# A change to a kernel

A Trainium2 kernel in raw Bass. Each change is traced through the code before it is run; then its result is given, and at the end why.

## The kernel

This version passes the check below.

~~~python
from contextlib import ExitStack
import concourse.bass as bass
from concourse import mybir
F32 = mybir.dt.float32
I32 = mybir.dt.int32
ALU = mybir.AluOpType
ACT = mybir.ActivationFunctionType
P = 128
QUAD = 32
PER_GRAM = P // QUAD
def dlrm_tower_kernel(nc, bottom, ids, tables, w1, b1, w2, b2, w3, out):
    B, FEAT = ids.shape
    D = bottom.shape[1]
    N1, N2 = w1.shape[1], w2.shape[1]
    CHUNKS = B // P
    COLS = FEAT - 1
    TILES = -(-COLS // PER_GRAM)
    LAST_ROWS = (COLS - (TILES - 1) * PER_GRAM) * QUAD
    QUADS = -(-FEAT // 4)
    GROUPS = P // PER_GRAM
    GSTEP = 128
    PER_EVAC = 8
    EVACS = GROUPS // PER_EVAC
    K1 = N1 // P
    PAIR_ROWS = FEAT * (FEAT - 1) // 2
    def quad(q):
        return range(4 * q, min(4 * q + 4, FEAT))
    with ExitStack() as ctx:
        def sb(name, shape, dt=F32):
            return ctx.enter_context(nc.sbuf_tensor(name, shape, dt))
        def ps(name, shape):
            return ctx.enter_context(nc.psum_tensor(name, shape, F32))
        def sem(name):
            return ctx.enter_context(nc.semaphore(name))
        ids_sb = sb("ids_sb", [P, CHUNKS * FEAT], I32)
        rows = sb("rows", [P, CHUNKS, FEAT, D])
        ET = sb("ET", [P, 2, P, QUAD])
        Z = sb("Z", [P, 2, TILES, P])
        W1Z = sb("W1Z", [P, TILES, N1])
        W1A = sb("W1A", [P, N1])
        W1B = sb("W1B", [P, N1])
        W2S = sb("W2S", [P, K1, N2])
        W3S = sb("W3S", [P, N2])
        b1_sb = sb("b1_sb", [1, N1])
        b2_sb = sb("b2_sb", [1, N2])
        ones = sb("ones", [1, P])
        ident = sb("ident", [P, P])
        bot = sb("bot", [P, CHUNKS, D])
        botT = sb("botT", [P, CHUNKS, P])
        H1 = sb("H1", [P, N1])
        H1T = sb("H1T", [P, K1, P])
        prod = sb("prod", [P, N2])
        y = sb("y", [P, CHUNKS])
        pT = [ps(f"pT{i}", [P, 4 * P]) for i in range(2)]
        pG = [ps(f"pG{i}", [P, PER_EVAC * GSTEP]) for i in range(2)]
        pH = ps("pH", [P, N1])
        pF = ps("pF", [P, N2])
        ids_in = sem("ids_in")
        bot_in = sem("bot_in")
        weights_in = sem("weights_in")
        w1z_in = sem("w1z_in")
        rows_in = [[sem(f"rows_in_{c}_{q}") for q in range(QUADS)] for c in range(CHUNKS)]
        ident_zero = sem("ident_zero")
        ident_done = sem("ident_done")
        consts_done = sem("consts_done")
        pads_done = sem("pads_done")
        w1z_zeroed = sem("w1z_zeroed")
        bot_transposed = sem("bot_transposed")
        bot_moved = sem("bot_moved")
        transposed = sem("transposed")
        et_act = sem("et_act")
        et_dve = sem("et_dve")
        grams = sem("grams")
        z_act = sem("z_act")
        z_dve = sem("z_dve")
        dense1 = sem("dense1")
        h1_done = sem("h1_done")
        h1_transposed = sem("h1_transposed")
        h1t_done = sem("h1t_done")
        dense2 = sem("dense2")
        y_done = sem("y_done")
        out_done = sem("out_done")
        block = ctx.enter_context(nc.Block())
        quads_of = {0: [q for q in range(QUADS) if q % 2 == 0], 1: [q for q in range(QUADS) if q % 2]}
        def quads_moved(c, q, side):
            return c * len(quads_of[side]) + sum(x <= q for x in quads_of[side])
        @block.sync
        def _(sp):
            sp.dma_start(ids_sb[:, :], ids.rearrange("(p c) f -> p (c f)", c=CHUNKS)).then_inc(ids_in, 16)
            sp.dma_start(bot[:, :, :], bottom.rearrange("(p c) d -> p c d", c=CHUNKS)).then_inc(bot_in, 16)
            sp.dma_start(W1A[:, :], w1[0:D, :]).then_inc(weights_in, 16)
            sp.dma_start(W1B[:, :], w1[D + PAIR_ROWS:D + PAIR_ROWS + D, :]).then_inc(weights_in, 16)
            sp.dma_start(b1_sb[:, :], b1.rearrange("(a n) -> a n", a=1)).then_inc(weights_in, 16)
            sp.dma_start(b2_sb[:, :], b2.rearrange("(a n) -> a n", a=1)).then_inc(weights_in, 16)
            sp.dma_start(W2S[:, :, :], w2.rearrange("(k p) n -> p k n", p=P)).then_inc(weights_in, 16)
            sp.dma_start(W3S[:, :], w3.rearrange("n a -> a n").to_broadcast([P, N2])).then_inc(weights_in, 16)
            sp.wait_ge(w1z_zeroed, 1)
            for f in range(1, FEAT):
                t, r = divmod(f - 1, PER_GRAM)
                at = D + f * (f - 1) // 2
                sp.dma_start(W1Z[QUAD * r:QUAD * r + f, t, :], w1[at:at + f, :]).then_inc(w1z_in, 16)
            sp.wait_ge(y_done, CHUNKS)
            sp.dma_start(out.rearrange("(p c) a -> p (c a)", c=CHUNKS), y[:, :]).then_inc(out_done, 16)
            sp.wait_ge(out_done, 16)
        @block.gpsimd
        def _(pool):
            pool.wait_ge(ids_in, 16)
            for c in range(CHUNKS):
                for f in range(FEAT):
                    pool.indirect_dma_start(
                        out=rows[:, c, f, :], out_offset=None, in_=tables[f][:, :],
                        in_offset=bass.IndirectOffsetOnAxis(ap=ids_sb[:, c * FEAT + f:c * FEAT + f + 1], axis=0),
                    ).then_inc(rows_in[c][f // 4], 16)
                if c == 0:
                    pool.wait_ge(ident_zero, 1)
                    pool.affine_select(out=ident[:, :], in_=ident[:, :], compare_op=ALU.not_equal, fill=1.0,
                                       base=0, pattern=[[-1, P]], channel_multiplier=1).then_inc(ident_done, 1)
        def move_rows(engine_copy, eng, c, q, moved):
            eng.wait_ge(transposed, c * QUADS + q + 1)
            n = len(quad(q))
            engine_copy(ET[:, c % 2, :, 4 * q:4 * q + n].rearrange("d p f -> d f p"),
                        pT[(c * QUADS + q) % 2][:, 0:n * P].rearrange("d (f p) -> d f p", p=P)).then_inc(moved, 1)
        def move_gram(engine_copy, eng, c, u, half, moved):
            eng.wait_ge(grams, c * EVACS + u + 1)
            if c >= 2 and u == 0:
                eng.wait_ge(dense1, c - 1)
            src = pG[(c * EVACS + u) % 2][:, :].rearrange("m (j n) -> m j n", n=GSTEP)
            for s in (2 * half, 2 * half + 1):
                for r in range(PER_GRAM):
                    cols = range(r, COLS, PER_GRAM)
                    last = engine_copy(
                        Z[QUAD * r:QUAD * r + QUAD, c % 2, 0:len(cols), u * PER_EVAC * PER_GRAM + s:(u + 1) * PER_EVAC * PER_GRAM:PER_GRAM],
                        src[QUAD * s:QUAD * s + QUAD, :, COLS * s + r:COLS * s + COLS:PER_GRAM].rearrange("m j t -> m t j"))
            last.then_inc(moved, 1)
        @block.scalar
        def _(act):
            for c in range(CHUNKS):
                for q in quads_of[1]:
                    if c >= 2 and q == 1:
                        act.wait_ge(grams, (c - 1) * EVACS)
                    move_rows(nc.scalar.copy, act, c, q, et_act)
                for u in range(EVACS):
                    move_gram(nc.scalar.copy, act, c, u, 1, z_act)
                act.wait_ge(dense1, c + 1)
                if c:
                    act.wait_ge(h1_transposed, c)
                nc.scalar.activation(H1[:, :], pH[:, :], ACT.Relu).then_inc(h1_done, 1)
        @block.vector
        def _(dve):
            nc.vector.memset(ident[:, :], 0.0).then_inc(ident_zero, 1)
            nc.vector.memset(ones[:, :], 1.0).then_inc(consts_done, 1)
            nc.vector.memset(ET[:, :, :, FEAT:QUAD], 0.0).then_inc(pads_done, 1)
            nc.vector.memset(W1Z[:, :, :], 0.0).then_inc(w1z_zeroed, 1)
            dve.wait_ge(bot_transposed, 1)
            nc.vector.tensor_copy(botT[:, :, :].rearrange("d c p -> d (c p)"), pT[1][:, :]).then_inc(bot_moved, 1)
            for c in range(CHUNKS):
                for q in quads_of[0]:
                    if c >= 2 and q == 0:
                        dve.wait_ge(grams, (c - 1) * EVACS)
                    move_rows(nc.vector.tensor_copy, dve, c, q, et_dve)
                for u in range(EVACS):
                    move_gram(nc.vector.tensor_copy, dve, c, u, 0, z_dve)
                dve.wait_ge(h1_transposed, c + 1)
                nc.vector.tensor_copy(H1T[:, :, :].rearrange("n k p -> n (k p)"), pH[:, :]).then_inc(h1t_done, 1)
                dve.wait_ge(dense2, c + 1)
                if c == 0:
                    dve.wait_ge(weights_in, 6 * 16)
                nc.vector.scalar_tensor_tensor(out=prod[:, :], in0=pF[:, :], scalar=0.0, in1=W3S[:, :],
                                               op0=ALU.max, op1=ALU.mult, accum_out=y[:, c:c + 1]).then_inc(y_done, 1)
        @block.tensor
        def _(pe):
            pe.wait_ge(ident_done, 1)
            pe.wait_ge(bot_in, 16)
            for c in range(CHUNKS):
                last = nc.tensor.transpose(pT[1][:, c * P:(c + 1) * P], bot[:, c, :], ident[:, :])
            last.then_inc(bot_transposed, 1)
            for c in range(CHUNKS):
                for q in range(QUADS):
                    k = c * QUADS + q
                    pe.wait_ge(rows_in[c][q], 16 * len(quad(q)))
                    if k == 1:
                        pe.wait_ge(bot_moved, 1)
                    if k >= 2:
                        cc, qq = divmod(k - 2, QUADS)
                        side = qq % 2
                        pe.wait_ge((et_dve, et_act)[side], quads_moved(cc, qq, side))
                    for i, f in enumerate(quad(q)):
                        last = nc.tensor.transpose(pT[k % 2][:, i * P:(i + 1) * P], rows[:, c, f, :], ident[:, :])
                    last.then_inc(transposed, 1)
                if c == 0:
                    pe.wait_ge(pads_done, 1)
                pe.wait_ge(et_dve, quads_moved(c, QUADS, 0))
                pe.wait_ge(et_act, quads_moved(c, QUADS, 1))
                for u in range(EVACS):
                    k = c * EVACS + u
                    if k >= 2:
                        pe.wait_ge(z_dve, k - 1)
                        pe.wait_ge(z_act, k - 1)
                    for j in range(PER_EVAC):
                        jj = u * PER_EVAC + j
                        last = nc.tensor.matmul(pG[k % 2][:, j * GSTEP:j * GSTEP + PER_GRAM * COLS],
                                                ET[:, c % 2, PER_GRAM * jj:PER_GRAM * (jj + 1), :],
                                                ET[:, c % 2, PER_GRAM * jj:PER_GRAM * (jj + 1), 1:FEAT],
                                                start=True, stop=True)
                    last.then_inc(grams, 1)
                if c == 0:
                    pe.wait_ge(consts_done, 1)
                    pe.wait_ge(weights_in, 6 * 16)
                    pe.wait_ge(w1z_in, 16 * COLS)
                if c:
                    pe.wait_ge(h1t_done, c)
                nc.tensor.matmul(pH[:, :], ones[:, :], b1_sb[:, :], start=True, stop=False)
                nc.tensor.matmul(pH[:, :], botT[:, c, :], W1A[:, :], start=False, stop=False)
                nc.tensor.matmul(pH[:, :], botT[:, c, :], W1B[:, :], start=False, stop=False)
                pe.wait_ge(z_dve, (c + 1) * EVACS)
                pe.wait_ge(z_act, (c + 1) * EVACS)
                for t in range(TILES):
                    k = P if t < TILES - 1 else LAST_ROWS
                    last = nc.tensor.matmul(pH[:, :], Z[0:k, c % 2, t, :], W1Z[0:k, t, :], start=False,
                                            stop=t == TILES - 1)
                last.then_inc(dense1, 1)
                pe.wait_ge(h1_done, c + 1)
                for k in range(K1):
                    last = nc.tensor.transpose(pH[:, k * P:(k + 1) * P], H1[:, k * P:(k + 1) * P], ident[:, :])
                last.then_inc(h1_transposed, 1)
                if c:
                    pe.wait_ge(y_done, c)
                nc.tensor.matmul(pF[:, :], ones[:, :], b2_sb[:, :], start=True, stop=False)
                pe.wait_ge(h1t_done, c + 1)
                for k in range(K1):
                    last = nc.tensor.matmul(pF[:, :], H1T[:, k, :], W2S[:, k, :], start=False, stop=k == K1 - 1)
                last.then_inc(dense2, 1)
def kernel(**inputs):
    import numpy as np
    import concourse.bacc as bacc
    from concourse.bass_utils import run_bass_kernel_spmd
    n_tables = sum(name.startswith("tbl_") for name in inputs)
    names = ["r_bottom_mlp_out", "ids"] + [f"tbl_{i}" for i in range(n_tables)] + ["W_top1", "b_top1", "W_top2", "b_top2", "W_top3"]
    nc = bacc.Bacc("TRN2", target_bir_lowering=False, num_devices=1)
    arrays, aps = {}, {}
    for name in names:
        a = np.ascontiguousarray(inputs[name])
        arrays[f"in_{name}"] = a
        aps[name] = nc.dram_tensor(f"in_{name}", a.shape, mybir.dt.from_np(a.dtype), kind="ExternalInput").ap()
    out = nc.dram_tensor("out_y", (inputs["ids"].shape[0], 1), F32, kind="ExternalOutput").ap()
    dlrm_tower_kernel(nc, aps["r_bottom_mlp_out"], aps["ids"], [aps[f"tbl_{i}"] for i in range(n_tables)],
                      aps["W_top1"], aps["b_top1"], aps["W_top2"], aps["b_top2"], aps["W_top3"], out)
    r = run_bass_kernel_spmd(nc, [arrays], core_ids=[0])
    return r.results[0]["out_y"]
~~~

## The check

Each version is built for the chip and then run in the instruction-level simulator with its race detector on. The run must end, and the outputs must be finite and agree with the reference within bounds. A version can fail by a data race, a semaphore race, a deadlock, NaN or inf, wrong values, a read of memory that it has not written, or a refusal by the build. The simulator fills memory that was never written with NaN and refuses most reads of bytes that still belong to an earlier tile. The race detector takes semaphore waits and drains, with what follows from them, as order. Queue order serves between TensorE's matmuls and transposes, except in the row-tile case below; on another engine it does not order a compute instruction's write after an earlier compute instruction's read, whatever the distance. It also counts as data races, when nothing orders them, two engines on one PSUM bank and 32-partition quadrant, reads included; two matmuls from different row tiles of one tiling mode into one bank and quadrant; and two Pool instructions in which different Q7 cores both read or both write the same 16 partitions, the cores being counted from each operand's start partition. A wait on an engine's compute instruction covers its earlier compute instructions. Most reads of SBUF or PSUM bytes last written under another tensor's name are refused, padding included.

## Change 1, to the kernel above

~~~diff
--- before.py
+++ after.py
@@ -2,29 +2,60 @@
 import concourse.bass as bass
 from concourse import mybir
 F32 = mybir.dt.float32
+F16 = mybir.dt.float16
+BF16 = mybir.dt.bfloat16
 I32 = mybir.dt.int32
 ALU = mybir.AluOpType
 ACT = mybir.ActivationFunctionType
 P = 128
 QUAD = 32
 PER_GRAM = P // QUAD
+N_ONE_HOT = 5
+ONE_HOT_ROWS = 2048
+def plan_tables(vocab):
+    middle = sorted(range(len(vocab)), key=lambda f: (vocab[f], abs(f - len(vocab) // 2)))
+    small = [f for f in middle if vocab[f] == min(vocab) and vocab[f] % 8 == 0 and vocab[f] < ONE_HOT_ROWS]
+    one_hot = sorted(small[:N_ONE_HOT])
+    runs = []
+    for f in range(len(vocab)):
+        if f in one_hot:
+            continue
+        if runs and runs[-1][-1] == f - 1 and f % 4:
+            runs[-1].append(f)
+        else:
+            runs.append([f])
+    return one_hot, runs
 def dlrm_tower_kernel(nc, bottom, ids, tables, w1, b1, w2, b2, w3, out):
     B, FEAT = ids.shape
     D = bottom.shape[1]
     N1, N2 = w1.shape[1], w2.shape[1]
     CHUNKS = B // P
-    COLS = FEAT - 1
-    TILES = -(-COLS // PER_GRAM)
-    LAST_ROWS = (COLS - (TILES - 1) * PER_GRAM) * QUAD
-    QUADS = -(-FEAT // 4)
+    TILES = -(-FEAT // PER_GRAM)
+    LAST_ROWS = (FEAT - (TILES - 1) * PER_GRAM) * QUAD
     GROUPS = P // PER_GRAM
-    GSTEP = 128
-    PER_EVAC = 8
-    EVACS = GROUPS // PER_EVAC
     K1 = N1 // P
     PAIR_ROWS = FEAT * (FEAT - 1) // 2
-    def quad(q):
-        return range(4 * q, min(4 * q + 4, FEAT))
+    BANK = 512
+    one_hot, runs = plan_tables([t.shape[0] for t in tables])
+    RUNS = len(runs)
+    slot = {f: i for i, f in enumerate(f for run in runs for f in run)}
+    TBL_ROWS = tables[one_hot[0]].shape[0]
+    TK = 8
+    TP = TBL_ROWS // TK
+    TP16 = TP // 16 * 16
+    CUT = TILES - 2
+    stages = [[(0, TILES)] for _ in range(CHUNKS - 1)] + [[(0, CUT), (CUT, TILES)]]
+    units = []
+    for c in range(CHUNKS):
+        for t0, t1 in stages[c]:
+            step, per = (128, 8) if t1 - t0 > 2 else (32, 16)
+            units += [(c, t0, t1, step, j0, per) for j0 in range(0, GROUPS, per)]
+    def units_until(c, t1):
+        return sum((u[0], u[2]) <= (c, t1) for u in units)
+    def stage_runs(t0, t1):
+        return [i for i, run in enumerate(runs) if 4 * t0 <= run[0] < 4 * t1]
+    def runs_moved(c, i, side):
+        return c * len(range(side, RUNS, 2)) + sum(x % 2 == side for x in range(i + 1))
     with ExitStack() as ctx:
         def sb(name, shape, dt=F32):
             return ctx.enter_context(nc.sbuf_tensor(name, shape, dt))
@@ -33,38 +64,66 @@
         def sem(name):
             return ctx.enter_context(nc.semaphore(name))
         ids_sb = sb("ids_sb", [P, CHUNKS * FEAT], I32)
-        rows = sb("rows", [P, CHUNKS, FEAT, D])
-        ET = sb("ET", [P, 2, P, QUAD])
+        ids_h = sb("ids_h", [P, N_ONE_HOT, CHUNKS], F16)
+        ids_b = sb("ids_b", [P, 2, B], F16)
+        row_i = sb("row_i", [P, TK], I32)
+        row_f = sb("row_f", [P, TK])
+        tbl = sb("tbl", [P, N_ONE_HOT, TK, D])
+        part1 = sb("part1", [P, 2, TK, D], BF16)
+        part2 = sb("part2", [P, 2, TK, D], BF16)
+        part3 = sb("part3", [P, 2, TK, D], BF16)
+        rest = sb("rest", [P, 2, TK, D])
+        hot = sb("hot", [P, 2, TK, B], BF16)
+        rows = sb("rows", [P, 2, len(slot), D])
+        ET = sb("ET", [P, CHUNKS, P, QUAD])
         Z = sb("Z", [P, 2, TILES, P])
         W1Z = sb("W1Z", [P, TILES, N1])
         W1A = sb("W1A", [P, N1])
         W1B = sb("W1B", [P, N1])
+        W1AB = sb("W1AB", [P, N1])
         W2S = sb("W2S", [P, K1, N2])
         W3S = sb("W3S", [P, N2])
-        b1_sb = sb("b1_sb", [1, N1])
+        b1_sb = sb("b1_sb", [P, N1])
         b2_sb = sb("b2_sb", [1, N2])
         ones = sb("ones", [1, P])
         ident = sb("ident", [P, P])
+        ident_h = sb("ident_h", [P, P], F16)
         bot = sb("bot", [P, CHUNKS, D])
         botT = sb("botT", [P, CHUNKS, P])
         H1 = sb("H1", [P, N1])
         H1T = sb("H1T", [P, K1, P])
         prod = sb("prod", [P, N2])
         y = sb("y", [P, CHUNKS])
-        pT = [ps(f"pT{i}", [P, 4 * P]) for i in range(2)]
-        pG = [ps(f"pG{i}", [P, PER_EVAC * GSTEP]) for i in range(2)]
+        pT = [ps(f"pT{i}", [P, BANK]) for i in range(2)]
+        pG = [ps(f"pG{i}", [P, 2 * BANK]) for i in range(2)]
         pH = ps("pH", [P, N1])
         pF = ps("pF", [P, N2])
         ids_in = sem("ids_in")
+        tbl_in = [sem(f"tbl_in_{n}") for n in range(N_ONE_HOT)]
         bot_in = sem("bot_in")
+        w1ab_in = sem("w1ab_in")
         weights_in = sem("weights_in")
         w1z_in = sem("w1z_in")
-        rows_in = [[sem(f"rows_in_{c}_{q}") for q in range(QUADS)] for c in range(CHUNKS)]
+        rows_in = [[sem(f"rows_in_{c}_{i}") for i in range(RUNS)] for c in range(CHUNKS)]
         ident_zero = sem("ident_zero")
         ident_done = sem("ident_done")
-        consts_done = sem("consts_done")
+        ident_h_done = sem("ident_h_done")
+        row_i_done = sem("row_i_done")
+        row_f_done = sem("row_f_done")
+        ids_h_done = sem("ids_h_done")
+        ids_spread = sem("ids_spread")
+        ids_b_done = sem("ids_b_done")
+        part1_done = sem("part1_done")
+        part2_done = sem("part2_done")
+        part3_done = sem("part3_done")
+        rest_done = sem("rest_done")
+        hot_done = sem("hot_done")
+        looked_up = sem("looked_up")
+        lookup_moved = sem("lookup_moved")
+        ones_done = sem("ones_done")
         pads_done = sem("pads_done")
         w1z_zeroed = sem("w1z_zeroed")
+        w1ab_done = sem("w1ab_done")
         bot_transposed = sem("bot_transposed")
         bot_moved = sem("bot_moved")
         transposed = sem("transposed")
@@ -80,23 +139,26 @@
         dense2 = sem("dense2")
         y_done = sem("y_done")
         out_done = sem("out_done")
+        dve_chain = sem("dve_chain")
         block = ctx.enter_context(nc.Block())
-        quads_of = {0: [q for q in range(QUADS) if q % 2 == 0], 1: [q for q in range(QUADS) if q % 2]}
-        def quads_moved(c, q, side):
-            return c * len(quads_of[side]) + sum(x <= q for x in quads_of[side])
         @block.sync
         def _(sp):
             sp.dma_start(ids_sb[:, :], ids.rearrange("(p c) f -> p (c f)", c=CHUNKS)).then_inc(ids_in, 16)
-            sp.dma_start(bot[:, :, :], bottom.rearrange("(p c) d -> p c d", c=CHUNKS)).then_inc(bot_in, 16)
-            sp.dma_start(W1A[:, :], w1[0:D, :]).then_inc(weights_in, 16)
-            sp.dma_start(W1B[:, :], w1[D + PAIR_ROWS:D + PAIR_ROWS + D, :]).then_inc(weights_in, 16)
-            sp.dma_start(b1_sb[:, :], b1.rearrange("(a n) -> a n", a=1)).then_inc(weights_in, 16)
+            for n, f in enumerate(one_hot):
+                t = tables[f].rearrange("(p k) d -> p k d", k=TK)
+                sp.dma_start(tbl[0:TP16, n, :, :], t[0:TP16, :, :]).then_inc(tbl_in[n], 16)
+                sp.dma_start(tbl[TP16:TP, n, :, :], t[TP16:TP, :, :]).then_inc(tbl_in[n], 16)
+                if n == 0:
+                    sp.dma_start(bot[:, :, :], bottom.rearrange("(p c) d -> p c d", c=CHUNKS)).then_inc(bot_in, 16)
+            sp.dma_start(W1A[:, :], w1[0:D, :]).then_inc(w1ab_in, 16)
+            sp.dma_start(W1B[:, :], w1[D + PAIR_ROWS:D + PAIR_ROWS + D, :]).then_inc(w1ab_in, 16)
+            sp.dma_start(b1_sb[:, :], b1.rearrange("(a n) -> a n", a=1).to_broadcast([P, N1])).then_inc(weights_in, 16)
             sp.dma_start(b2_sb[:, :], b2.rearrange("(a n) -> a n", a=1)).then_inc(weights_in, 16)
             sp.dma_start(W2S[:, :, :], w2.rearrange("(k p) n -> p k n", p=P)).then_inc(weights_in, 16)
             sp.dma_start(W3S[:, :], w3.rearrange("n a -> a n").to_broadcast([P, N2])).then_inc(weights_in, 16)
             sp.wait_ge(w1z_zeroed, 1)
             for f in range(1, FEAT):
-                t, r = divmod(f - 1, PER_GRAM)
+                t, r = divmod(f, PER_GRAM)
                 at = D + f * (f - 1) // 2
                 sp.dma_start(W1Z[QUAD * r:QUAD * r + f, t, :], w1[at:at + f, :]).then_inc(w1z_in, 16)
             sp.wait_ge(y_done, CHUNKS)
@@ -104,125 +166,190 @@
             sp.wait_ge(out_done, 16)
         @block.gpsimd
         def _(pool):
+            pool.wait_ge(ident_zero, 1)
+            pool.affine_select(out=ident[:, :], in_=ident[:, :], compare_op=ALU.not_equal, fill=1.0,
+                               base=0, pattern=[[-1, P]], channel_multiplier=1).then_inc(ident_done, 1)
+            pool.iota(row_i[:, :], pattern=[[1, TK]], base=0, channel_multiplier=TK).then_inc(row_i_done, 1)
             pool.wait_ge(ids_in, 16)
             for c in range(CHUNKS):
-                for f in range(FEAT):
-                    pool.indirect_dma_start(
-                        out=rows[:, c, f, :], out_offset=None, in_=tables[f][:, :],
-                        in_offset=bass.IndirectOffsetOnAxis(ap=ids_sb[:, c * FEAT + f:c * FEAT + f + 1], axis=0),
-                    ).then_inc(rows_in[c][f // 4], 16)
-                if c == 0:
-                    pool.wait_ge(ident_zero, 1)
-                    pool.affine_select(out=ident[:, :], in_=ident[:, :], compare_op=ALU.not_equal, fill=1.0,
-                                       base=0, pattern=[[-1, P]], channel_multiplier=1).then_inc(ident_done, 1)
-        def move_rows(engine_copy, eng, c, q, moved):
-            eng.wait_ge(transposed, c * QUADS + q + 1)
-            n = len(quad(q))
-            engine_copy(ET[:, c % 2, :, 4 * q:4 * q + n].rearrange("d p f -> d f p"),
-                        pT[(c * QUADS + q) % 2][:, 0:n * P].rearrange("d (f p) -> d f p", p=P)).then_inc(moved, 1)
-        def move_gram(engine_copy, eng, c, u, half, moved):
-            eng.wait_ge(grams, c * EVACS + u + 1)
-            if c >= 2 and u == 0:
+                for i, run in enumerate(runs):
+                    if c >= 2:
+                        pool.wait_ge(transposed, (c - 2) * RUNS + i + 1)
+                    for f in run:
+                        pool.indirect_dma_start(
+                            out=rows[:, c % 2, slot[f], :], out_offset=None, in_=tables[f][:, :],
+                            in_offset=bass.IndirectOffsetOnAxis(ap=ids_sb[:, c * FEAT + f:c * FEAT + f + 1], axis=0),
+                        ).then_inc(rows_in[c][i], 16)
+        def move_run(engine_copy, eng, c, i, moved):
+            eng.wait_ge(transposed, c * RUNS + i + 1)
+            f0, n = runs[i][0], len(runs[i])
+            engine_copy(ET[:, c, :, f0:f0 + n].rearrange("d p f -> d f p"),
+                        pT[(c * RUNS + i) % 2][:, 0:n * P].rearrange("d (f p) -> d f p", p=P)).then_inc(moved, 1)
+        def move_gram(engine_copy, eng, k, half, moved):
+            c, t0, t1, step, j0, per = units[k]
+            eng.wait_ge(grams, k + 1)
+            if c >= 2 and t0 == 0 and j0 == 0:
                 eng.wait_ge(dense1, c - 1)
-            src = pG[(c * EVACS + u) % 2][:, :].rearrange("m (j n) -> m j n", n=GSTEP)
+            f0, f1 = PER_GRAM * t0, min(PER_GRAM * t1, FEAT)
+            src = pG[k % 2][:, 0:per * step].rearrange("m (j n) -> m j n", n=step)
             for s in (2 * half, 2 * half + 1):
                 for r in range(PER_GRAM):
-                    cols = range(r, COLS, PER_GRAM)
+                    n = len(range(f0 + r, f1, PER_GRAM))
+                    at = (f1 - f0) * s
                     last = engine_copy(
-                        Z[QUAD * r:QUAD * r + QUAD, c % 2, 0:len(cols), u * PER_EVAC * PER_GRAM + s:(u + 1) * PER_EVAC * PER_GRAM:PER_GRAM],
-                        src[QUAD * s:QUAD * s + QUAD, :, COLS * s + r:COLS * s + COLS:PER_GRAM].rearrange("m j t -> m t j"))
+                        Z[QUAD * r:QUAD * r + QUAD, c % 2, t0:t0 + n, j0 * PER_GRAM + s:(j0 + per) * PER_GRAM:PER_GRAM],
+                        src[QUAD * s:QUAD * s + QUAD, :, at + r:at + f1 - f0:PER_GRAM].rearrange("m j t -> m t j"))
             last.then_inc(moved, 1)
         @block.scalar
         def _(act):
+            def ids_and_part1(n):
+                act.wait_ge(tbl_in[n], 32)
+                if n >= 2:
+                    act.wait_ge(looked_up, n - 1)
+                nc.scalar.copy(part1[0:TP, n % 2, :, :], tbl[0:TP, n, :, :]).then_inc(part1_done, 1)
+                act.wait_ge(ids_spread, n + 1)
+                if n >= 2:
+                    act.wait_ge(hot_done, n - 1)
+                nc.scalar.copy(ids_b[:, n % 2, :], pT[n % 2][:, :]).then_inc(ids_b_done, 1)
+            def move_lookup(n):
+                act.wait_ge(looked_up, n + 1)
+                nc.scalar.copy(ET[:, :, :, one_hot[n]].rearrange("d c p -> d (c p)"),
+                               pG[n % 2][:, 0:B]).then_inc(lookup_moved, 1)
+            ids_and_part1(0)
+            for n in range(N_ONE_HOT):
+                if n + 1 < N_ONE_HOT:
+                    ids_and_part1(n + 1)
+                act.wait_ge(rest_done, n + 1)
+                nc.scalar.copy(part2[0:TP, n % 2, :, :], rest[0:TP, n % 2, :, :]).then_inc(part2_done, 1)
+                if n:
+                    move_lookup(n - 1)
+            move_lookup(N_ONE_HOT - 1)
+            k = 0
+            def relu_h1t(c):
+                act.wait_ge(h1_transposed, c + 1)
+                nc.scalar.activation(H1T[:, :, :].rearrange("n k p -> n (k p)"), pH[:, :], ACT.Relu).then_inc(h1t_done, 1)
             for c in range(CHUNKS):
-                for q in quads_of[1]:
-                    if c >= 2 and q == 1:
-                        act.wait_ge(grams, (c - 1) * EVACS)
-                    move_rows(nc.scalar.copy, act, c, q, et_act)
-                for u in range(EVACS):
-                    move_gram(nc.scalar.copy, act, c, u, 1, z_act)
-                act.wait_ge(dense1, c + 1)
-                if c:
-                    act.wait_ge(h1_transposed, c)
-                nc.scalar.activation(H1[:, :], pH[:, :], ACT.Relu).then_inc(h1_done, 1)
+                for t0, t1 in stages[c]:
+                    for i in stage_runs(t0, t1):
+                        if i % 2 == 1:
+                            move_run(nc.scalar.copy, act, c, i, et_act)
+                    if c and t0 == 0:
+                        relu_h1t(c - 1)
+                    while k < units_until(c, t1):
+                        move_gram(nc.scalar.copy, act, k, 1, z_act)
+                        k += 1
+            relu_h1t(CHUNKS - 1)
         @block.vector
         def _(dve):
             nc.vector.memset(ident[:, :], 0.0).then_inc(ident_zero, 1)
-            nc.vector.memset(ones[:, :], 1.0).then_inc(consts_done, 1)
-            nc.vector.memset(ET[:, :, :, FEAT:QUAD], 0.0).then_inc(pads_done, 1)
-            nc.vector.memset(W1Z[:, :, :], 0.0).then_inc(w1z_zeroed, 1)
-            dve.wait_ge(bot_transposed, 1)
-            nc.vector.tensor_copy(botT[:, :, :].rearrange("d c p -> d (c p)"), pT[1][:, :]).then_inc(bot_moved, 1)
-            for c in range(CHUNKS):
-                for q in quads_of[0]:
-                    if c >= 2 and q == 0:
-                        dve.wait_ge(grams, (c - 1) * EVACS)
-                    move_rows(nc.vector.tensor_copy, dve, c, q, et_dve)
-                for u in range(EVACS):
-                    move_gram(nc.vector.tensor_copy, dve, c, u, 0, z_dve)
-                dve.wait_ge(h1_transposed, c + 1)
-                nc.vector.tensor_copy(H1T[:, :, :].rearrange("n k p -> n (k p)"), pH[:, :]).then_inc(h1t_done, 1)
+            nc.vector.memset(ones[:, :], 1.0).then_inc(ones_done, 1)
+            dve.wait_ge(row_i_done, 1)
+            nc.vector.tensor_copy(row_f[:, :], row_i[:, :]).then_inc(row_f_done, 1)
+            dve.wait_ge(ident_done, 1)
+            nc.vector.tensor_copy(ident_h[:, :], ident[:, :]).then_inc(ident_h_done, 1)
+            dve.wait_ge(ids_in, 16)
+            ids_cf = ids_sb[:, :].rearrange("p (c f) -> p c f", f=FEAT)
+            for n, f in enumerate(one_hot):
+                nc.vector.tensor_copy(ids_h[:, n, :], ids_cf[:, :, f]).then_inc(ids_h_done, 1)
+            dve.wait_ge(row_f_done, 1)
+            for n in range(N_ONE_HOT):
+                dve.wait_ge(part1_done, n + 1)
+                if n >= 2:
+                    dve.wait_ge(part2_done, n - 1)
+                nc.vector.tensor_tensor(rest[0:TP, n % 2, :, :], tbl[0:TP, n, :, :], part1[0:TP, n % 2, :, :],
+                                        ALU.subtract).then_inc(rest_done, 1)
+                dve.wait_ge(ids_b_done, n + 1)
+                if n >= 2:
+                    dve.wait_ge(looked_up, n - 1)
+                for k in range(TK):
+                    last = nc.vector.tensor_scalar(hot[0:TP, n % 2, k, :], ids_b[0:TP, n % 2, :], row_f[0:TP, k:k + 1],
+                                                   None, ALU.is_equal)
+                last.then_inc(hot_done, 1)
+                dve.wait_ge(part2_done, n + 1)
+                dve.wait_ge(rest_done, n + 1)
+                nc.vector.tensor_tensor(part3[0:TP, n % 2, :, :], rest[0:TP, n % 2, :, :], part2[0:TP, n % 2, :, :],
+                                        ALU.subtract).then_inc(part3_done, 1)
+                if n == 0:
+                    nc.vector.memset(W1Z[:, :, :], 0.0).then_inc(w1z_zeroed, 1)
+                if n == 1:
+                    dve.wait_ge(bot_transposed, 1)
+                    nc.vector.tensor_copy(botT[:, :, :].rearrange("d c p -> d (c p)"), pH[:, :]).then_inc(bot_moved, 1)
+                if n == 2:
+                    nc.vector.memset(ET[:, :, :, FEAT:QUAD], 0.0).then_inc(pads_done, 1)
+                if n == 3:
+                    dve.wait_ge(w1ab_in, 32)
+                    nc.vector.tensor_tensor(W1AB[:, :], W1A[:, :], W1B[:, :], ALU.add).then_inc(w1ab_done, 1)
+            k = 0
+            def bias_h1(c):
+                dve.wait_ge(dense1, c + 1)
+                if c == 0:
+                    dve.wait_ge(weights_in, 4 * 16)
+                if c:
+                    dve.wait_ge(h1_transposed, c)
+                nc.vector.tensor_tensor(H1[:, :], pH[:, :], b1_sb[:, :], ALU.add).then_inc(h1_done, 1)
+            def dense3(c):
                 dve.wait_ge(dense2, c + 1)
-                if c == 0:
-                    dve.wait_ge(weights_in, 6 * 16)
                 nc.vector.scalar_tensor_tensor(out=prod[:, :], in0=pF[:, :], scalar=0.0, in1=W3S[:, :],
                                                op0=ALU.max, op1=ALU.mult, accum_out=y[:, c:c + 1]).then_inc(y_done, 1)
+            for c in range(CHUNKS):
+                for t0, t1 in stages[c]:
+                    for i in stage_runs(t0, t1):
+                        if i % 2 == 0:
+                            move_run(nc.vector.tensor_copy, dve, c, i, et_dve)
+                    while k < units_until(c, t1):
+                        move_gram(nc.vector.tensor_copy, dve, k, 0, z_dve)
+                        k += 1
+                    if c and t0 == 0:
+                        dense3(c - 1)
+                bias_h1(c)
+            dense3(CHUNKS - 1)
         @block.tensor
         def _(pe):
-            pe.wait_ge(ident_done, 1)
-            pe.wait_ge(bot_in, 16)
-            for c in range(CHUNKS):
-                last = nc.tensor.transpose(pT[1][:, c * P:(c + 1) * P], bot[:, c, :], ident[:, :])
-            last.then_inc(bot_transposed, 1)
-            for c in range(CHUNKS):
-                for q in range(QUADS):
-                    k = c * QUADS + q
-                    pe.wait_ge(rows_in[c][q], 16 * len(quad(q)))
-                    if k == 1:
-                        pe.wait_ge(bot_moved, 1)
+            def spread_ids(n):
+                pe.wait_ge(ids_h_done, n + 1)
+                if n >= 2:
+                    pe.wait_ge(ids_b_done, n - 1)
+                for c in range(CHUNKS):
+                    last = nc.tensor.matmul(pT[n % 2][:, c * P:(c + 1) * P],
+                                            ids_h[:, n, c:c + 1].to_broadcast([P, P]), ident_h[:, :],
+                                            start=True, stop=True)
+                last.then_inc(ids_spread, 1)
+            pe.wait_ge(ident_h_done, 1)
+            spread_ids(0)
+            spread_ids(1)
+            for n in range(N_ONE_HOT):
+                if n == 1:
+                    pe.wait_ge(bot_in, 16)
+                    for c in range(CHUNKS):
+                        last = nc.tensor.transpose(pH[:, c * P:(c + 1) * P], bot[:, c, :], ident[:, :])
+                    last.then_inc(bot_transposed, 1)
+                if n >= 2:
+                    pe.wait_ge(lookup_moved, n - 1)
+                pe.wait_ge(hot_done, n + 1)
+                for x, (part, done) in enumerate(((part1, part1_done), (part2, part2_done), (part3, part3_done))):
+                    pe.wait_ge(done, n + 1)
+                    for k in range(TK):
+                        last = nc.tensor.matmul(pG[n % 2][:, 0:B], part[0:TP, n % 2, k, :], hot[0:TP, n % 2, k, :],
+                                                start=x == 0 and k == 0, stop=x == 2 and k == TK - 1)
+                last.then_inc(looked_up, 1)
+                if n + 2 < N_ONE_HOT:
+                    spread_ids(n + 2)
+            def transpose_runs(c, t0, t1):
+                for i in stage_runs(t0, t1):
+                    k = c * RUNS + i
+                    pe.wait_ge(rows_in[c][i], 16 * len(runs[i]))
                     if k >= 2:
-                        cc, qq = divmod(k - 2, QUADS)
-                        side = qq % 2
-                        pe.wait_ge((et_dve, et_act)[side], quads_moved(cc, qq, side))
-                    for i, f in enumerate(quad(q)):
-                        last = nc.tensor.transpose(pT[k % 2][:, i * P:(i + 1) * P], rows[:, c, f, :], ident[:, :])
+                        cc, ii = divmod(k - 2, RUNS)
+                        pe.wait_ge((et_dve, et_act)[ii % 2], runs_moved(cc, ii, ii % 2))
+                    for x, f in enumerate(runs[i]):
+                        last = nc.tensor.transpose(pT[k % 2][:, x * P:(x + 1) * P], rows[:, c % 2, slot[f], :], ident[:, :])
                     last.then_inc(transposed, 1)
-                if c == 0:
-                    pe.wait_ge(pads_done, 1)
-                pe.wait_ge(et_dve, quads_moved(c, QUADS, 0))
-                pe.wait_ge(et_act, quads_moved(c, QUADS, 1))
-                for u in range(EVACS):
-                    k = c * EVACS + u
-                    if k >= 2:
-                        pe.wait_ge(z_dve, k - 1)
-                        pe.wait_ge(z_act, k - 1)
-                    for j in range(PER_EVAC):
-                        jj = u * PER_EVAC + j
-                        last = nc.tensor.matmul(pG[k % 2][:, j * GSTEP:j * GSTEP + PER_GRAM * COLS],
-                                                ET[:, c % 2, PER_GRAM * jj:PER_GRAM * (jj + 1), :],
-                                                ET[:, c % 2, PER_GRAM * jj:PER_GRAM * (jj + 1), 1:FEAT],
-                                                start=True, stop=True)
-                    last.then_inc(grams, 1)
-                if c == 0:
-                    pe.wait_ge(consts_done, 1)
-                    pe.wait_ge(weights_in, 6 * 16)
-                    pe.wait_ge(w1z_in, 16 * COLS)
-                if c:
-                    pe.wait_ge(h1t_done, c)
-                nc.tensor.matmul(pH[:, :], ones[:, :], b1_sb[:, :], start=True, stop=False)
-                nc.tensor.matmul(pH[:, :], botT[:, c, :], W1A[:, :], start=False, stop=False)
-                nc.tensor.matmul(pH[:, :], botT[:, c, :], W1B[:, :], start=False, stop=False)
-                pe.wait_ge(z_dve, (c + 1) * EVACS)
-                pe.wait_ge(z_act, (c + 1) * EVACS)
-                for t in range(TILES):
-                    k = P if t < TILES - 1 else LAST_ROWS
-                    last = nc.tensor.matmul(pH[:, :], Z[0:k, c % 2, t, :], W1Z[0:k, t, :], start=False,
-                                            stop=t == TILES - 1)
-                last.then_inc(dense1, 1)
+            def transpose_h1(c):
                 pe.wait_ge(h1_done, c + 1)
                 for k in range(K1):
                     last = nc.tensor.transpose(pH[:, k * P:(k + 1) * P], H1[:, k * P:(k + 1) * P], ident[:, :])
                 last.then_inc(h1_transposed, 1)
+            def dense_layer2(c):
                 if c:
                     pe.wait_ge(y_done, c)
                 nc.tensor.matmul(pF[:, :], ones[:, :], b2_sb[:, :], start=True, stop=False)
@@ -230,6 +357,50 @@
                 for k in range(K1):
                     last = nc.tensor.matmul(pF[:, :], H1T[:, k, :], W2S[:, k, :], start=False, stop=k == K1 - 1)
                 last.then_inc(dense2, 1)
+            pe.wait_ge(ids_b_done, N_ONE_HOT)
+            pe.wait_ge(lookup_moved, N_ONE_HOT)
+            pe.wait_ge(pads_done, 1)
+            pe.wait_ge(bot_moved, 1)
+            ku = 0
+            for c in range(CHUNKS):
+                for t0, t1 in stages[c]:
+                    transpose_runs(c, t0, t1)
+                    if c and t0 == 0:
+                        transpose_h1(c - 1)
+                    i = stage_runs(t0, t1)[-1]
+                    for side, moved in ((i % 2, (et_dve, et_act)[i % 2]), (1 - i % 2, (et_dve, et_act)[1 - i % 2])):
+                        pe.wait_ge(moved, runs_moved(c, i, side))
+                    f0, f1 = PER_GRAM * t0, min(PER_GRAM * t1, FEAT)
+                    while ku < units_until(c, t1):
+                        _, _, _, step, j0, per = units[ku]
+                        if ku >= 2:
+                            pe.wait_ge(z_dve, ku - 1)
+                            pe.wait_ge(z_act, ku - 1)
+                        for j in range(per):
+                            s0 = PER_GRAM * (j0 + j)
+                            last = nc.tensor.matmul(pG[ku % 2][:, j * step:j * step + PER_GRAM * (f1 - f0)],
+                                                    ET[:, c, s0:s0 + PER_GRAM, :],
+                                                    ET[:, c, s0:s0 + PER_GRAM, f0:f1], start=True, stop=True)
+                        last.then_inc(grams, 1)
+                        ku += 1
+                    if t0 == 0:
+                        if c == 0:
+                            pe.wait_ge(ones_done, 1)
+                            pe.wait_ge(weights_in, 4 * 16)
+                            pe.wait_ge(w1ab_done, 1)
+                            pe.wait_ge(w1z_in, 16 * (FEAT - 1))
+                        else:
+                            dense_layer2(c - 1)
+                        nc.tensor.matmul(pH[:, :], botT[:, c, :], W1AB[:, :], start=True, stop=False)
+                    pe.wait_ge(z_dve, ku)
+                    pe.wait_ge(z_act, ku)
+                    for t in range(t0, t1):
+                        k = P if t < TILES - 1 else LAST_ROWS
+                        last = nc.tensor.matmul(pH[:, :], Z[0:k, c % 2, t, :], W1Z[0:k, t, :], start=False,
+                                                stop=t == TILES - 1)
+                last.then_inc(dense1, 1)
+            transpose_h1(CHUNKS - 1)
+            dense_layer2(CHUNKS - 1)
 def kernel(**inputs):
     import numpy as np
     import concourse.bacc as bacc
~~~

### Trace

1. Hunks in diff order.
- Header: adds F16, BF16, `plan_tables`, `one_hot`, `runs`, `slot`, `stages` and `units`; `TILES` is now counted over FEAT.
- Buffers: adds `ids_h`, `ids_b`, `row_i`, `row_f`, `tbl`, `part1..3`, `rest`, `hot`, `W1AB`, `ident_h`. `rows` falls to two chunks, `ET` grows to CHUNKS chunks, `b1_sb` spreads over 128 partitions.
- PSUM: pT, pG, pH, pF keep 2+4+1+1 banks. Many semaphores are added, among them `dve_chain`, which has no user.
- sync: table loads into `tbl_in[n]` (32 each), `w1ab_in` 32, `weights_in` 64; W1Z is placed by `divmod(f, PER_GRAM)`.
- gpsimd: `affine_select` and `iota` come first, then gathers by run with a wait on `transposed`.
- scalar: bf16 parts, ids copies, lookup moves, run and gram moves, Relu to `H1T`.
- vector: one-hot rows, `rest`, `part3`, memsets, `W1AB`, moves, `bias_h1`, `dense3`.
- tensor: `spread_ids`, 24 lookup matmuls per table, staged Grams, dense layers.

2. Shapes. Vocabulary sizes and FEAT are not printed. The code fixes D = 128 (transposes fill all of pT), CHUNKS = 4 (`ids_b`, B columns, from all 512 columns of pT) and N1 = 512 (`H1T` from pH). FEAT = 26 and 1000-row tables serve as the worked case: TP = 125, TP16 = 112, TILES = 7, LAST_ROWS = 64, CUT = 5. `one_hot` is then 11..15 and the runs are 0-3, 4-7, 8-10, 16-19, 20-23, 24-25, so RUNS = 6.

3. Space. ET 65536, rows 21504, tbl 20480, hot 16384, W1Z 14336, parts 12288, rest 8192, Z 7168 and W1A/W1B/W1AB 6144 give 172032 bytes. The others add about 21 KB at N2 = 256. The total is near 193 KB against about 212,800 bytes, so there is room.

4. Is the lookup correct? `spread_ids` multiplies a broadcast stationary `ids_h[k,n,c]` by the fp16 identity, so pT[m, c*128+p] = ids[p,c]. Ids below 2048 are exact in fp16. `iota` gives 8p+k, which matches `"(p k) d -> p k d"`. The `hot` matmuls sum three bf16 parts in fp32 over 24 matmuls, with start only on the first. The output of 512 fp32 columns is one bank. Values agree.

5. Does buffer reuse race in the lookup? For n = 2, `part1` slot 0 is rewritten after `looked_up` >= 1, which follows `hot_done`, `part2_done` and `part3_done` of table 0. `rest` slot 0 was read by the Vector engine for part3(0). Its rewrite waits `part1_done` >= 3, which follows `looked_up` >= 1 and therefore `part3_done` >= 1. `hot` and `part3` wait `looked_up` >= n-1, `ids_b` waits `hot_done` >= n-1, and pT waits `ids_b_done` >= n-1. The Vector read of `row_f` waits `row_f_done`, and `part3` waits `rest_done`. All are ordered.

6. Can the lookup lock up? ACT at n = 1 needs `ids_spread` >= 3. TensorE gives it after lookup 0, which needs part2(0), and ACT issued that at n = 0. TensorE's n = 2 needs `lookup_moved` >= 1, which ACT gives after part2(1). The Vector wait on `bot_transposed` after part3(1) needs TensorE at n = 1 before its lookup, where only `bot_in` stands ahead. No cycle appears.

7. Bank handover to the main loop: TensorE waits `ids_b_done` 5, `lookup_moved` 5, `pads_done` and `bot_moved` before reusing pT, pG and pH. In chunk c >= 1, `dense_layer2(c-1)` waits `h1t_done` >= c before pH starts again. Units with k >= 2 wait z counts k-1. The gather for c = 2, run 0 waits `transposed` >= 1. These hold.

8. Middle chunk, c = 1. The stage is (0,7). All six runs are transposed, and the waits use i = 5: `et_act` >= runs_moved(1,5,1) = 6 and `et_dve` >= 6. ET[:,1] then holds columns 0..25 and the pads 26..31. Each Gram writes 104 columns at steps of 128, inside a bank. Z tile 6 gets quads 0 and 1, and the matmul reads 64 rows, exactly the written ones. Column f = 0 meets zero rows of W1Z, which the memset wrote.

9. Last chunk, c = 3. The stages are (0,5) and (5,7). In the first, `stage_runs(0, 5)` keeps runs with run[0] < 20: i = 0..3. The waits cover only runs up to i = 3. The Gram's moving operand is `ET[:, c, s0:s0 + PER_GRAM, f0:f1]`, columns 0..19, all written. What does the stationary operand read? It is `ET[:, c, s0:s0 + PER_GRAM, :]`, all 32 columns. Who has written columns 20..25 of ET[:,3]?

10. Writers of ET are the pad memset (`FEAT:QUAD`, 26..31), `move_lookup` (11..15 here), and `move_run`. Columns 20..25 come from runs 4 and 5, whose transposes stand in `transpose_runs(3, 5, 7)`, after this stage's Grams on TensorE. Their moves wait `transposed` >= 23 and 24, so no schedule puts them earlier. ET now has a separate region per chunk (`[P, CHUNKS, P, QUAD]`, index c), so no older chunk's finite data lies there. The bytes are never written at that point.

11. Could another vocabulary avoid it? The last two tiles hold at least five features, and `plan_tables` takes at most five, ties going to those nearest the middle. The code itself needs a gathered run there, since `stage_runs(t0, t1)[-1]` would fail on an empty list. Some late column therefore stays unwritten in the first stage.

12. Does the unused half excuse it? The Gram rows i = 20..25 of each sample become NaN, and `move_gram` copies all 32 rows of each quad into Z. W1Z is zero at rows i >= f, but zero times NaN is NaN, so pH for c = 3 would be NaN over all 128 samples. The later stage does not overwrite tiles 0..4.

13. Remaining places. In the second stage the step is 32 and per is 16: 24 columns per Gram, 512 in one bank. `units_until` counts 4+4+4+4+2 = 18 units, and both sides use the same list. `bias_h1` has one PSUM input. `H1` is rewritten after `h1_transposed`. No further fault shows.

14. Weighing: races and deadlock close. The certain fault is the first Gram of chunk 3, stage (0,5), which reads ET columns 20..25 before anything has written them. Its direct form is a read of never-written memory; NaN in pH is the same fault seen later. The forecast is a failure by such a read, with NaN as the nearest alternative label.

Verdict before the run: it reads memory that it has not written, or goes out of bounds (chance of passing: 4 in 100).

### Result

The version read memory that it had not written, or went out of bounds.

~~~text
RuntimeError: Attempt to read data for sbuf tensor ET (id: 18) accessed memory that's partially uninitialized
~~~

## Trying a fix

Steps 9 and 10 found this fault. The message's ET is the stationary operand of chunk 3's first-stage Grams, with the columns from PER_GRAM * CUT to FEAT unwritten. A repair must give them finite values before lookup moves and late runs. Zeros do, since W1Z is zero there.

~~~diff
--- before.py
+++ after.py
@@ -244,4 +244,5 @@
             nc.vector.memset(ident[:, :], 0.0).then_inc(ident_zero, 1)
             nc.vector.memset(ones[:, :], 1.0).then_inc(ones_done, 1)
+            nc.vector.memset(ET[:, CHUNKS - 1, :, PER_GRAM * CUT:FEAT], 0.0)
             dve.wait_ge(row_i_done, 1)
             nc.vector.tensor_copy(row_f[:, :], row_i[:, :]).then_inc(row_f_done, 1)
~~~

The Vector memset stands before the first hot_done, so any lookup move follows it. TensorE's wait on pads_done covers it too, before every Gram and run transpose. The late moves wait for transposed, which follows the first-stage Grams, so neither the zeros nor their readers race with the overwrite. Space and counts stay the same. The remaining risk is a second fault in the last stage or a race report that the halt hid. Chance of passing: 87 in 100.

The patched version passed the check.

The run confirms that this one memset is enough in the simulator; the patched version was not run on a chip. It cures the fault and keeps both stages. "must give them finite values before lookup moves" is too strong: transposing and moving all runs before the first Grams would also do, giving up the split's overlap, and in the worked case the lookup moves write only columns 11..15. The check asked for no other mending.

## Why change 1 failed

The deciding rule, no read before a write, comes from the check: for a matmul such as these Grams the whole extent of an operand counts, whatever use its product has. Before the change TensorE waited for every quad's move before a chunk's Grams.

On a chip (not run) the leftover bytes also meet zero weights: finite ones do no harm, NaN or infinity would spoil chunk 3.

The trace in hindsight. Steps 9 and 10 decided it, and what they say holds. One reason is false, without effect on the verdict: step 2 takes N1 = 512 from `H1T` and pH, but those agree for any N1 that is a multiple of 128; it is the copy of all of pH into `botT` that gives N1 = CHUNKS * P = 512. FEAT 26 and 1000-row tables in step 2 are an assumption, as the shapes are not printed; step 11 carries the finding past that case. Step 12's NaN in pH was not reached, since the run stopped at the read. The result settles the doubt about ET; the patched version's pass supports the closings on races and deadlock in the simulator only.

To carry over. When a change splits a producer loop into stages, compare the full extent of every operand in the early stage, the stationary one included, with what has been written by then. A zero weight downstream does not make an unwritten operand safe.
